# A change to a kernel

A Trainium2 kernel in raw Bass. Each change is traced through the code before it is run; then its result is given, and at the end why.

## The reference

~~~python
import numpy as np
import jax
import jax.numpy as jnp
def _softmax(x, axis=-1):
    return jax.nn.softmax(x, axis=axis)
def _gelu(x):
    return jax.nn.gelu(x, approximate=True)
def _silu(x):
    return jax.nn.silu(x)
def _sigmoid(x):
    return jax.nn.sigmoid(x)
def _layernorm(x, axis=-1, eps=1e-05):
    m = jnp.mean(x, axis=axis, keepdims=True)
    v = jnp.var(x, axis=axis, keepdims=True)
    return (x - m) / jnp.sqrt(v + eps)
def _scatter_add(tgt, idx, src, axis=0):
    return tgt.at[idx].add(src)
def _segment_sum(src, seg, n):
    return jax.ops.segment_sum(src, seg, n)
kernel_name = 'mk_macaron_d1_jaxref_r8_b32a26'
def setup_inputs(seed: int=0):
    np.random.seed(seed)
    _w = jnp.asarray
    def _L0_attn_setup():
        import jax, jax.numpy as jnp
        import numpy as np
        D_MODEL = 256
        N_HEADS = 16
        HEAD_DIM = D_MODEL // N_HEADS
        ROPE_THETA = 10000.0
        BATCH = 2
        SEQ_LEN = 256
        def _apply_rope(x):
            S = x.shape[2]
            inv_freq = 1.0 / ROPE_THETA ** (jnp.arange(0, HEAD_DIM, 2, dtype=jnp.float32) / HEAD_DIM)
            t = jnp.arange(S, dtype=jnp.float32)
            freqs = jnp.outer(t, inv_freq)
            cos = jnp.cos(freqs)
            sin = jnp.sin(freqs)
            x1 = x[..., 0::2]
            x2 = x[..., 1::2]
            rot = jnp.stack([x1 * cos - x2 * sin, x1 * sin + x2 * cos], axis=-1)
            return rot.reshape(x.shape)
        key = jax.random.key(seed)
        ks = jax.random.split(key, 5)
        scale = 1.0 / np.sqrt(D_MODEL)
        x = jax.random.normal(ks[0], (BATCH, SEQ_LEN, D_MODEL), dtype=jnp.float32)
        Wq = jax.random.normal(ks[1], (D_MODEL, D_MODEL), dtype=jnp.float32) * scale
        Wk = jax.random.normal(ks[2], (D_MODEL, D_MODEL), dtype=jnp.float32) * scale
        Wv = jax.random.normal(ks[3], (D_MODEL, D_MODEL), dtype=jnp.float32) * scale
        Wo = jax.random.normal(ks[4], (D_MODEL, D_MODEL), dtype=jnp.float32) * scale
        return {'x': x, 'Wq': Wq, 'Wk': Wk, 'Wv': Wv, 'Wo': Wo}
    _L0_attn_in = _L0_attn_setup()
    def _L0_ffn_setup():
        import jax, jax.numpy as jnp
        import numpy as np
        EPS = 1e-08
        def _bit_quant(w):
            scale = jnp.maximum(jnp.mean(jnp.abs(w)), EPS)
            w_ternary = jnp.clip(jnp.round(w / scale), -1.0, 1.0)
            return w + jax.lax.stop_gradient(w_ternary - w)
        key = jax.random.key(seed)
        k = jax.random.split(key, 5)
        emb, dff = (256, 1024)
        B, S = (4, 256)
        x = jax.random.normal(k[0], (B, S, emb), dtype=jnp.float32)
        w1 = jax.random.normal(k[1], (dff, emb), dtype=jnp.float32) * 0.02
        b1 = jax.random.normal(k[2], (dff,), dtype=jnp.float32) * 0.02
        w2 = jax.random.normal(k[3], (emb, dff), dtype=jnp.float32) * 0.02
        b2 = jax.random.normal(k[4], (emb,), dtype=jnp.float32) * 0.02
        return {'x': x, 'w1': w1, 'b1': b1, 'w2': w2, 'b2': b2}
    _L0_ffn_in = _L0_ffn_setup()
    _d = {'L0_attn_x': _L0_attn_in['x'], 'L0_attn_Wq': _L0_attn_in['Wq'], 'L0_attn_Wk': _L0_attn_in['Wk'], 'L0_attn_Wv': _L0_attn_in['Wv'], 'L0_attn_Wo': _L0_attn_in['Wo'], 'L0_ffn_w1': _L0_ffn_in['w1'], 'L0_ffn_b1': _L0_ffn_in['b1'], 'L0_ffn_w2': _L0_ffn_in['w2'], 'L0_ffn_b2': _L0_ffn_in['b2']}
    _x0 = _d['L0_attn_x']
    _d['L0_attn_x'] = jax.random.normal(jax.random.fold_in(jax.random.key(seed), 1), (16, 256, 256), dtype=_x0.dtype)
    del _x0
    return _d
def reference(L0_attn_x, L0_attn_Wq, L0_attn_Wk, L0_attn_Wv, L0_attn_Wo, L0_ffn_w1, L0_ffn_b1, L0_ffn_w2, L0_ffn_b2):
    def _L0_attn_ref(x, Wq, Wk, Wv, Wo):
        import jax, jax.numpy as jnp
        import numpy as np
        D_MODEL = 256
        N_HEADS = 16
        HEAD_DIM = D_MODEL // N_HEADS
        ROPE_THETA = 10000.0
        BATCH = 2
        SEQ_LEN = 256
        def _apply_rope(x):
            S = x.shape[2]
            inv_freq = 1.0 / ROPE_THETA ** (jnp.arange(0, HEAD_DIM, 2, dtype=jnp.float32) / HEAD_DIM)
            t = jnp.arange(S, dtype=jnp.float32)
            freqs = jnp.outer(t, inv_freq)
            cos = jnp.cos(freqs)
            sin = jnp.sin(freqs)
            x1 = x[..., 0::2]
            x2 = x[..., 1::2]
            rot = jnp.stack([x1 * cos - x2 * sin, x1 * sin + x2 * cos], axis=-1)
            return rot.reshape(x.shape)
        B, S, _ = x.shape
        q = (x @ Wq.T).reshape(B, S, N_HEADS, HEAD_DIM).transpose(0, 2, 1, 3)
        k = (x @ Wk.T).reshape(B, S, N_HEADS, HEAD_DIM).transpose(0, 2, 1, 3)
        v = (x @ Wv.T).reshape(B, S, N_HEADS, HEAD_DIM).transpose(0, 2, 1, 3)
        q = _apply_rope(q)
        k = _apply_rope(k)
        scores = jnp.einsum('bhqd,bhkd->bhqk', q, k) / np.sqrt(HEAD_DIM).astype(np.float32)
        causal = jnp.tril(jnp.ones((S, S), dtype=bool))
        scores = jnp.where(causal, scores, -jnp.inf)
        attn = jax.nn.softmax(scores, axis=-1)
        out = jnp.einsum('bhqk,bhkd->bhqd', attn, v)
        out = out.transpose(0, 2, 1, 3).reshape(B, S, N_HEADS * HEAD_DIM)
        return out @ Wo.T
    def _L0_ffn_ref(x, w1, b1, w2, b2):
        import jax, jax.numpy as jnp
        import numpy as np
        EPS = 1e-08
        def _bit_quant(w):
            scale = jnp.maximum(jnp.mean(jnp.abs(w)), EPS)
            w_ternary = jnp.clip(jnp.round(w / scale), -1.0, 1.0)
            return w + jax.lax.stop_gradient(w_ternary - w)
        w1q = _bit_quant(w1)
        w2q = _bit_quant(w2)
        h = jnp.einsum('bsd,fd->bsf', x, w1q) + b1
        h = jax.nn.gelu(h, approximate=False)
        return jnp.einsum('bsf,df->bsd', h, w2q) + b2
    x = L0_attn_x
    x = x + 0.5 * _L0_ffn_ref(_layernorm(x, axis=-1), L0_ffn_w1, L0_ffn_b1, L0_ffn_w2, L0_ffn_b2)
    x = x + _L0_attn_ref(_layernorm(x, axis=-1), L0_attn_Wq, L0_attn_Wk, L0_attn_Wv, L0_attn_Wo)
    x = x + 0.5 * _L0_ffn_ref(_layernorm(x, axis=-1), L0_ffn_w1, L0_ffn_b1, L0_ffn_w2, L0_ffn_b2)
    return x
_drawn_inputs = setup_inputs
def setup_inputs(seed=0):
    import zlib
    import numpy as np
    out = dict(_drawn_inputs(seed))
    spreads = {}
    factors = {'L0_attn_Wq': 8.0,
     'L0_attn_Wk': 8.0,
     'L0_attn_Wv': 8.0,
     'L0_attn_Wo': 8.0,
     'L0_ffn_b1': 8.0,
     'L0_ffn_b2': 200.0}
    for name, (base, spread) in spreads.items():
        noise = np.random.default_rng([zlib.crc32(name.encode()), seed]).standard_normal(out[name].shape)
        drawn = base * np.exp(spread * noise) if base else spread * noise
        out[name] = jnp.asarray(drawn.astype(out[name].dtype))
    for name, factor in factors.items():
        out[name] = (out[name] * factor).astype(out[name].dtype)
    return out
~~~

## The kernel

This version passes the check below. Parts that the changes do not touch are left out, as marked.

~~~python
import concourse.bass as bass
from concourse import mybir
from contextlib import ExitStack
import numpy as np
F32 = mybir.dt.float32
F32R = mybir.dt.float32r
BF16 = mybir.dt.bfloat16
ALU = mybir.AluOpType
ACT = mybir.ActivationFunctionType
AX = mybir.AxisListType
P = 128
BATCH, SEQ, D, F, HEADS = 16, 256, 256, 1024, 16
HD = D // HEADS
KC = D // P
FC = F // P
TILES = BATCH * SEQ // P
CT = 4
CHUNKS = TILES // CT
LAST = CHUNKS - 1
CN = CT * P
QT = SEQ // P
GROUPS = HEADS // 4
BY_ACT = (0, 2, 4)
BY_DVE = (1, 3, 5, 6, 7)
LN_EPS = 1e-5
QUANT_EPS = 1e-8
MASKED = -1e30
PARTS = 3
SPLIT = 6 * HD
ROWS = SPLIT + PARTS
def macaron_kernel(nc, x, w1t, b1, w2t, b2, wqk, wv, wo, rope_cos, rope_sin, out):
    ctx = ExitStack()
    with ctx:
        def sb(name, shape, dt=F32):
            return ctx.enter_context(nc.sbuf_tensor(name, shape, dt))
        def bank(name):
            return ctx.enter_context(nc.psum_tensor(name, [P, 512], F32))
        def sem(name):
            return ctx.enter_context(nc.semaphore(name))
        banks = [bank(f"bank{i}") for i in range(8)]
        scratch = nc.dram_tensor("qk_parts", (BATCH, PARTS, 2, 2, HD // 2, HEADS, SEQ), BF16, kind="Internal").ap()
        res = sb("res", [P, TILES, D])
        w1q = sb("w1q", [P, KC, F], F32R)
        w2q = sb("w2q", [P, FC, D], F32R)
        b1c = sb("b1c", [P, FC])
        b2h = sb("b2h", [P, D])
        wqk_hi, wqk_lo = sb("wqk_hi", [P, KC, 2 * D], F32R), sb("wqk_lo", [P, KC, 2 * D], F32R)
# ... lines 48 to 51 left out
        ident = sb("ident", [P, P])
        ident_b = sb("ident_b", [P, P], BF16)
        mask_qk = sb("mask_qk", [P, 4, P], BF16)
        mask_kq = sb("mask_kq", [P, 4, P], BF16)
        ones_mean = sb("ones_mean", [P, P])
        ones_rows = sb("ones_rows", [PARTS, SEQ], BF16)
# ... lines 58 to 73 left out
        const_ready, b2_ready = sem("const_ready"), sem("b2_ready")
        s_fold, s_fold2, s_tot, s_mean, s_thr, s_low1, s_low, s_quant = (sem(n) for n in (
            "w1_fold", "w2_fold", "w_tot", "w_mean", "w_thr", "w1_low", "w2_low", "w_quant"))
        s_whi, s_wlo = sem("s_whi"), sem("s_wlo")
        ln_stat, ln_mom, ln_rstd, xn_ready = (sem(n) for n in (
            "ln_stat", "ln_mom", "ln_rstd", "xn_ready"))
        xt_ps, xt_hi_s, xt_lo_s = sem("xt_ps"), sem("xt_hi_s"), sem("xt_lo_s")
        h_ready, g_ready, ghi_s, ghi_act, glo_s = sem("h_ready"), sem("g_ready"), sem("ghi_s"), sem("ghi_act"), sem("glo_s")
        y_ready, y_done, xb_ready = sem("y_ready"), sem("y_done"), sem("xb_ready")
        out_s = sem("out_s")
        def normaliser(pool, step, done, n, tiles):
# ... lines 85 to 98 left out
        def moments(pool, n):
            pool.wait_ge(ln_stat, CT * n + CT)
            normaliser(pool, ln_mom, ln_rstd, n, CT)
        def ln_stats(c):
            for t in range(CT):
                nc.vector.bn_stats(stats[:, t, :], res[:, CT * c + t, :]).then_inc(ln_stat, 1)
        def ln_apply(dve, c, n):
            dve.wait_ge(ln_rstd, 2 * n + 2)
            for t in range(CT):
                nc.vector.tensor_scalar(xn[:, t, :], res[:, CT * c + t, :], mean[:, t:t + 1], rstd[:, t:t + 1],
                                        ALU.subtract, ALU.mult).then_inc(xn_ready, 1)
        def transpose_x(pe, n):
            pe.wait_ge(xn_ready, CT * n + CT)
            pe.wait_ge(xt_lo_s, KC * n)
            for k in range(KC):
                for t in range(CT):
                    last = nc.tensor.transpose(banks[k][:, t * P:(t + 1) * P], xn[:, t, k * P:(k + 1) * P], ident[:])
                last.then_inc(xt_ps, 1)
        def round_xt(act, n):
            for k in range(KC):
                act.wait_ge(xt_ps, KC * n + k + 1)
                nc.scalar.copy(xt_hi[:, k, :], banks[k][:]).then_inc(xt_hi_s, 1)
        def split_xt(dve, n):
            for k in range(KC):
                dve.wait_ge(xt_hi_s, KC * n + k + 1)
                nc.vector.tensor_tensor(xt_lo[:, k, :], banks[k][:], xt_hi[:, k, :].bitcast(F32), ALU.subtract)\
                  .then_inc(xt_lo_s, 1)
        def constants(pool):
            for n, (m, value) in enumerate(((ident, 0.0), (minus_half, -0.5), (ones_mean, 1.0 / (D * F)), (ident_b, 0.0),
                                            (mask_qk, 0.0), (mask_kq, 0.0), (pad_cols, 0.0),
                                            (ones_rows, 1.0))):
                pool.memset(m[:], value).then_inc(const_ready, 1)
            pool.wait_ge(const_ready, 8)
            pool.memset(pad_cols[:, 0:1], 1.0).then_inc(const_ready, 1)
            for m in (ident, ident_b):
                pool.affine_select(out=m[:], in_=m[:], compare_op=ALU.not_equal, fill=1.0, base=0,
                                   pattern=[[-1, P]], channel_multiplier=1).then_inc(const_ready, 1)
            pool.affine_select(out=mask_qk[:], in_=mask_qk[:], compare_op=ALU.is_ge, fill=MASKED, base=0,
                               pattern=[[0, 4], [-1, P]], channel_multiplier=1).then_inc(const_ready, 1)
            pool.affine_select(out=mask_kq[:], in_=mask_kq[:], compare_op=ALU.is_ge, fill=MASKED, base=0,
                               pattern=[[0, 4], [1, P]], channel_multiplier=-1).then_inc(const_ready, 1)
        def feed_forward(phase):
            base = phase * CHUNKS
            norm = phase * (CHUNKS + 1)
            h_bank, y_bank = banks[2:6], banks[6:8]
            with nc.sbuf_tensor(f"g{phase}", [P, FC, CN], F32) as g, \
                    nc.sbuf_tensor(f"g_hi{phase}", [P, FC, CN], F32R) as g_hi, \
                    nc.sbuf_tensor(f"g_lo{phase}", [P, FC, CN], F32R) as g_lo, ExitStack() as staging:
                if phase == 0:
                    def st(name, shape):
                        return staging.enter_context(nc.sbuf_tensor(name, shape, F32))
                    w1f, w2f, b2f = st("w1f", [P, KC, F]), st("w2f", [P, FC, D]), st("b2f", [P, D])
                    wqk_f, wv_f, wo_f = st("wqk_f", [P, KC, 2 * D]), st("wv_f", [P, KC, D]), st("wo_f", [P, KC, D])
                    raw = [w1f[:].rearrange("p c f -> p (c f)"), w2f[:].rearrange("p c f -> p (c f)")]
                    tern = [w1q[:].rearrange("p c f -> p (c f)"), w2q[:].rearrange("p c f -> p (c f)")]
                    att_weights = ((wqk_hi, wqk_lo, wqk_f, wqk), (wv_hi, wv_lo, wv_f, wv), (wo_hi, wo_lo, wo_f, wo))
                block = staging.enter_context(nc.Block())
                def threshold(m):
                    nc.vector.wait_ge(s_mean, m + 1)
                    nc.vector.tensor_scalar(thr[:, m, 0:1], y_bank[m][:, 0:1], QUANT_EPS, 0.5, ALU.max, ALU.mult).then_inc(s_thr, 1)
                    nc.vector.wait_ge(s_thr, 2 * m + 1)
                    nc.vector.tensor_scalar(thr[:, m, 1:2], thr[:, m, 0:1], -1.0, None, ALU.mult).then_inc(s_thr, 1)
                @block.sync
                def _(sp):
                    if phase == 0:
                        def load_x(c):
                            sp.dma_start(res[:, bass.ts(c, CT), :], x[bass.ts(c, CN), :].rearrange("(t p) d -> p t d", p=P))\
                              .then_inc(x_in, 16)
# ... lines 167 to 180 left out
                    else:
                        with sp.Fori(0, CHUNKS) as c:
                            sp.wait_ge(y_done, CT * (base + c) + CT + 2)
                            sp.dma_start(out[bass.ts(c, CN), :].rearrange("(t p) d -> p t d", p=P), res[:, bass.ts(c, CT), :])\
                              .then_inc(out_s, 16)
# ... lines 186 to 198 left out
                    def residual(c):
                        pool.wait_ge(xn_ready, CT * (norm + c) + CT)
                        pool.tensor_tensor(res[:, bass.ts(c, CT), :], res[:, bass.ts(c, CT), :],
                                           b2h[:].unsqueeze(1).broadcast_to([P, CT, D]), ALU.add).then_inc(xb_ready, 1)
# ... lines 203 to 213 left out
                def _(dve):
                    if phase == 0:
                        dve.sem_inc(y_done, 2)
                        dve.wait_ge(x_in, 16)
                        ln_stats(0)
                        for k in range(KC):
                            dve.wait_ge(w1_in[k], 16)
                            nc.vector.tensor_reduce(wsum[:, 16 * k:16 * k + 16], w1f[:, k, :].rearrange("p (a b) -> p a b", b=64),
                                                    AX.X, ALU.add, apply_absolute_value=True).then_inc(s_fold, 1)
                        dve.wait_ge(s_fold, 2)
                        nc.vector.tensor_reduce(wtot[:, 0:1], wsum[:], AX.X, ALU.add).then_inc(s_tot, 1)
                        ln_apply(dve, 0, 0)
                        threshold(0)
                        for half in range(2):
# ... lines 228 to 232 left out
                            nc.vector.scalar_tensor_tensor(w1q[:, :, f], w1f[:, :, f], thr[:, 0, 0:1], w1q[:, :, f].bitcast(F32),
                                                           ALU.is_gt, ALU.subtract).then_inc(s_quant, 1)
                            if half == 0:
                                split_xt(dve, 0)
                                dve.wait_ge(s_fold2, 4)
                                nc.vector.tensor_reduce(wtot[:, 1:2], wsum2[:], AX.X, ALU.add).then_inc(s_tot, 1)
                        threshold(1)
                    def low_part(gc, f):
                        if f in BY_ACT:
                            dve.wait_ge(ghi_act, len(BY_ACT) * gc + BY_ACT.index(f) + 1)
                        else:
                            dve.wait_ge(ghi_s, len(BY_DVE) * gc + BY_DVE.index(f) + 1)
                        nc.vector.tensor_tensor(g_lo[:, f, :], g[:, f, :], g_hi[:, f, :].bitcast(F32), ALU.subtract)\
                          .then_inc(glo_s, 1)
                    def ternary_w2(k):
                        piece = slice(k * 512, (k + 1) * 512)
                        dve.wait_ge(s_low, k + 1)
                        nc.vector.scalar_tensor_tensor(tern[1][:, piece], raw[1][:, piece], thr[:, 1, 0:1],
                                                       tern[1][:, piece].bitcast(F32), ALU.is_gt, ALU.subtract)\
                          .then_inc(s_quant, 1)
                    def chunk(c, following):
                        gc, n = c + base, c + norm + 1
                        first = phase == 0 and isinstance(c, int) and c == 0
                        if following is not None:
                            if phase == 0 and (first or not isinstance(c, int)):
                                dve.wait_ge(x_in, 16 * c + 32)
                            ln_stats(following)
                        for f in range(FC):
                            if f in BY_DVE:
                                dve.wait_ge(g_ready, 4 + FC * gc + f + 1)
                                nc.vector.tensor_copy(g_hi[:, f, :], g[:, f, :]).then_inc(ghi_s, 1)
                            if f > 0:
                                if first and f % 2 == 1:
                                    ternary_w2(f // 2)
                                low_part(gc, f - 1)
                        low_part(gc, FC - 1)
                        if following is not None:
                            ln_apply(dve, following, n)
                        dve.wait_ge(xb_ready, gc + 1)
                        for t in range(CT):
                            if t == 2 and following is not None:
                                split_xt(dve, n)
                            dve.wait_ge(y_ready, CT * gc + t + 1)
                            nc.vector.scalar_tensor_tensor(res[:, CT * c + t, :], y_bank[t % 2][:, 0:D], 0.5,
                                                           res[:, CT * c + t, :], ALU.mult, ALU.add).then_inc(y_done, 1)
                    if phase == 0:
                        chunk(0, 1)
                    with dve.Fori(1 - phase, LAST) as c:
                        chunk(c, c + 1)
                    chunk(LAST, 0 if phase == 0 else None)
                    dve.wait_ge(y_done, CT * (base + CHUNKS) + 2)
                @block.scalar
                def _(act):
                    act.preload_act_table(ACT.Gelu)
                    if phase == 0:
                        act.sem_inc(g_ready, 4)
                        with nc.allow_non_contiguous_dma(reason="b1 is 4 KiB in all"):
                            act.dma_start(b1c[:], b1.rearrange("(c p) -> p c", p=P)).then_inc(bias_in, 16)
                        act.dma_start(b2f[:], b2.partition_broadcast(P)).then_inc(bias_in, 16)
                    def chunk(c, more):
                        gc = c + base
                        for f in range(FC):
                            act.wait_ge(h_ready, FC * gc + f + 1)
                            nc.scalar.activation(g[:, f, :], h_bank[f % 4][:], ACT.Gelu, bias=b1c[:, f:f + 1]).then_inc(g_ready, 1)
                            if f - 1 in BY_ACT:
                                act.wait_ge(g_ready, 4 + FC * gc + f)
                                nc.scalar.copy(g_hi[:, f - 1, :], g[:, f - 1, :]).then_inc(ghi_act, 1)
                        if more:
                            round_xt(act, c + norm + 1)
                    if phase == 0:
                        act.wait_ge(w2_in, 32)
                        for k in range(4):
                            nc.scalar.activation(g[:, k, :], raw[1][:, k * 512:(k + 1) * 512], ACT.Abs,
                                                 accum_out=wsum2[:, k:k + 1]).then_inc(s_fold2, 1)
                        round_xt(act, 0)
                        act.wait_ge(attw_in, 80)
                        for hi, _, full, _ in att_weights:
                            nc.scalar.copy(hi[:], full[:]).then_inc(s_whi, 1)
                        act.wait_ge(bias_in, 32)
                        act.wait_ge(s_fold2, 4)
                    with act.Fori(0, LAST) as c:
                        chunk(c, True)
                    chunk(LAST, phase == 0)
                @block.tensor
                def _(pe):
                    def chunk(c, more):
                        gc = c + base
                        n = c + norm
                        first = phase == 0 and isinstance(c, int) and c == 0
                        pe.wait_ge(xt_hi_s, KC * n + KC)
                        pe.wait_ge(xt_lo_s, KC * n + KC)
                        for f in range(FC):
                            if f == FC // 2 and first:
                                pe.wait_ge(s_quant, 2)
                            pe.wait_ge(g_ready, FC * gc + f + 1)
                            for i, (k, part) in enumerate((k, part) for part in (xt_hi, xt_lo) for k in range(KC)):
                                last = nc.tensor.matmul(h_bank[f % 4][:], w1q[:, k, f * P:(f + 1) * P], part[:, k, :],
                                                        start=i == 0, stop=i == 2 * KC - 1)
                            last.then_inc(h_ready, 1)
                        for t in range(CT):
                            if t == 2 and more:
                                transpose_x(pe, n + 1)
                            if t == 0 and first:
                                pe.wait_ge(s_quant, 3)
                            pe.wait_ge(y_done, CT * gc + t + 1)
                            for f in range(FC):
                                if t == 0 and first:
                                    pe.wait_ge(s_quant, 3 + f // 2)
                                if t == 0:
                                    pe.wait_ge(glo_s, FC * gc + f + 1)
                                for part in (g_hi, g_lo):
                                    last = nc.tensor.matmul(y_bank[t % 2][:, 0:D], part[:, f, t * P:(t + 1) * P], w2q[:, f, :],
                                                            start=f == 0 and part is g_hi, stop=f == FC - 1 and part is g_lo)
                            last.then_inc(y_ready, 1)
                    if phase == 0:
                        pe.wait_ge(const_ready, 13)
                        for m in range(2):
                            pe.wait_ge(s_tot, m + 1)
                            nc.tensor.matmul(y_bank[m][:, 0:1], ones_mean[:], wtot[:, m:m + 1], start=True, stop=True)\
                              .then_inc(s_mean, 1)
                            if m == 0:
                                transpose_x(pe, 0)
                        pe.wait_ge(s_quant, 1)
                        chunk(0, True)
                    with pe.Fori(1 - phase, LAST) as c:
                        chunk(c, True)
                    chunk(LAST, phase == 0)
        feed_forward(0)
        with nc.sbuf_tensor("v_all", [P, TILES, D], F32) as v_all, ExitStack() as heads:
            q6, k6 = ([heads.enter_context(nc.sbuf_tensor(f"{n}6_{p}", [ROWS, HEADS, SEQ], BF16)) for p in range(2)] for n in "qk")
            v_pad = [heads.enter_context(nc.sbuf_tensor(f"v_pad{p}", [P, QT, HEADS, 32], F32)) for p in range(2)]
            loaded = [[sem(f"att_loaded{p}{h}") for h in range(2)] for p in range(2)]
            before = project(nc, heads, sem, banks, scratch, res, v_all, wqk_hi, wqk_lo, wv_hi, wv_lo, cos_t, sin_t, ident, ident_b,
                    stats, normaliser, mean, rstd, xn, xt_hi, xt_lo, q6, k6, v_pad, loaded, pad_cols, ones_rows)
            attend(nc, before, sem, banks, scratch, res, v_all, wo_hi, wo_lo, ident, ident_b, mask_qk, mask_kq, q6, k6, v_pad, loaded,
                   CHUNKS + 1, moments, ln_stats, ln_apply, transpose_x, round_xt, split_xt)
        feed_forward(1)
Q_RUNS = ((0, 0, 2), (2, 0, 3), (5, 0, 1))
K_RUNS = ((0, 0, 3), (3, 0, 1), (4, 0, 2))
LOADS = 16 * (len(Q_RUNS) + len(K_RUNS))
def load_heads(sp, scratch, q6, k6, loaded, at, par, half):
    heads = slice(8 * half, 8 * half + 8)
    for buf, qk, runs in ((q6, 0, Q_RUNS), (k6, 1, K_RUNS)):
        for slot, part, n in runs:
            sp.dma_start(buf[par][slot * HD:(slot + n) * HD, heads, :].rearrange("r h s -> r (h s)"),
                         scratch[at, part:part + n, qk, :, :, heads, :].rearrange("a e d h s -> (a e d) (h s)")
                         if n == 1 else scratch[at, part:part + n, qk, :, :, heads, :].rearrange("a e d h s -> a (e d) (h s)"))\
              .then_inc(loaded[par][half], 16)
def project(nc, ctx, sem, banks, scratch, res, v_all, wqk_hi, wqk_lo, wv_hi, wv_lo, cos_t, sin_t, ident, ident_b,
            stats, normaliser, mean, rstd, xn, xt_hi, xt_lo, q6, k6, v_pad, loaded, pad_cols, ones_rows):
    (stat_s, mom_s, rstd_s, xn_s, xt_ps, hi_s, lo_s, qk_ready, v_ready, rope_s, rot_s, top_s,
     rest_s, mid_s, low_s, v_done, ones_in) = (sem("qkv_" + n) for n in (
        "stat", "mom", "rstd", "xn", "xt_ps", "hi", "lo", "qk_ready", "v_ready", "rope", "rot", "top",
        "rest", "mid", "low", "v_done", "ones_in"))
    stored = [sem(f"qkv_stored{p}") for p in range(2)]
    xt_bank, qk_bank, v_bank = banks[0], (banks[1:3], banks[3:5]), banks[5:7]
    PAIRS = BATCH // 2
    def steady(eng, body):
        for b in range(2):
            body(b, b, 0)
        with eng.Fori(1, PAIRS - 2) as i:
            for k in range(2):
                body(2 * i + k, k, i)
        for b in range(BATCH - 4, BATCH):
            body(b, b % 2, b // 2)
    def known(b, least, most):
        return not isinstance(b, int) or least <= b <= most
    def four(name):
        return ctx.enter_context(nc.sbuf_tensor(name, [P, 2, 2 * SEQ], F32))
    by_cos, by_sin, rot, rest = four("by_cos"), four("by_sin"), four("rot"), [four(f"rest{p}") for p in range(2)]
    parts = [ctx.enter_context(nc.sbuf_tensor(f"parts{p}", [P, PARTS, 2, 2 * SEQ], BF16)) for p in range(2)]
    xt = [(xt_hi[:, :, k * SEQ:(k + 1) * SEQ], xt_lo[:, :, k * SEQ:(k + 1) * SEQ]) for k in range(2)]
    xt_view = xt_bank[:].rearrange("p (k n) -> p k n", k=KC)
    def project_vector(dve):
        def statistics(pair):
            for t in range(CT):
                nc.vector.bn_stats(stats[:, t, :], res[:, CT * pair + t, :]).then_inc(stat_s, 1)
        def normalise(b, par, pair):
            dve.wait_ge(rstd_s, 2 * pair)
            for t in range(QT):
                n = QT * par + t
                nc.vector.tensor_scalar(xn[:, n, :], res[:, QT * b + t, :], mean[:, n:n + 1], rstd[:, n:n + 1],
                                        ALU.subtract, ALU.mult).then_inc(xn_s, 1)
        def low_xt(b, par):
            dve.wait_ge(hi_s, b - 1)
            nc.vector.tensor_tensor(xt[par][1], xt_view, xt[par][0].bitcast(F32), ALU.subtract).then_inc(lo_s, 1)
        def take_rest(b, par):
            for t in range(2):
                dve.wait_ge(top_s, 2 * b + t + 1)
                nc.vector.tensor_tensor(rest[par][:, t, :], rot[:, t, :], parts[par][:, 0, t, :], ALU.subtract).then_inc(rest_s, 1)
        def rotate(b, par):
            for t in range(2):
                dve.wait_ge(qk_ready, 2 * b + t + 1)
                q = qk_bank[par][t][:].rearrange("p (e s) -> p e s", e=2)
                nc.vector.tensor_tensor(by_cos[:, t, :].rearrange("p (e s) -> p e s", e=2), q,
                                        cos_t[:].unsqueeze(1).broadcast_to([P, 2, SEQ]), ALU.mult)
                for e in range(2):
                    last = nc.vector.tensor_tensor(by_sin[:, t, e * SEQ:(e + 1) * SEQ], q[:, 1 - e, :], sin_t[:, e, :], ALU.mult)
                last.then_inc(rope_s, 1)
        def body(b, par, pair):
            if known(b, 1, BATCH):
                take_rest(b - 1, 1 - par)
            if known(b, 1, BATCH - 2):
                low_xt(b + 1, 1 - par)
            rotate(b, par)
            if isinstance(b, int) and b == 0:
                normalise(2, 0, 1)
            if known(b, 0, BATCH - 4):
                normalise(b + 3, 1 - par, pair + 1 + par)
            if par == 0 and known(b, 0, BATCH - 6):
                statistics(pair + 2)
        statistics(1)
        steady(dve, body)
        take_rest(BATCH - 1, 1)
    def project_gpsimd(pool):
        def moments(pair):
            pool.wait_ge(stat_s, CT * pair)
            normaliser(pool, mom_s, rstd_s, pair - 1, CT)
        def low(b, par):
            for t in range(2):
                pool.wait_ge(mid_s, 2 * b + t + 1)
                pool.tensor_tensor(parts[par][:, 2, t, :], rest[par][:, t, :], parts[par][:, 1, t, :], ALU.subtract).then_inc(low_s, 1)
        def body(b, par, pair):
            for t in range(2):
                pool.wait_ge(rope_s, 2 * b + t + 1)
                pool.tensor_tensor(rot[:, t, :], by_cos[:, t, :], by_sin[:, t, :], ALU.add).then_inc(rot_s, 1)
            if known(b, 1, BATCH):
                low(b - 1, 1 - par)
            if par == 0 and known(b, 0, BATCH - 6):
                moments(pair + 2)
        moments(1)
# ... lines 464 to 466 left out
        def round_xt(b, par):
            act.wait_ge(xt_ps, b - 1)
            nc.scalar.copy(xt[par][0], xt_view).then_inc(hi_s, 1)
        def middle(b, par):
            for t in range(2):
                act.wait_ge(rest_s, 2 * b + t + 1)
                nc.scalar.copy(parts[par][:, 1, t, :], rest[par][:, t, :]).then_inc(mid_s, 1)
        def body(b, par, pair):
            if known(b, 1, BATCH - 2):
                round_xt(b + 1, 1 - par)
            if known(b, 1, BATCH):
                middle(b - 1, 1 - par)
            act.wait_ge(v_ready, b + 1)
            nc.scalar.copy(v_all[:, bass.ts(b, QT), :].rearrange("p t d -> p (t d)"), v_bank[par][:]).then_inc(v_done, 1)
            if known(b, 2, BATCH):
                act.wait_ge(stored[par], 16 * pair)
            for t in range(2):
                act.wait_ge(rot_s, 2 * b + t + 1)
                nc.scalar.copy(parts[par][:, 0, t, :], rot[:, t, :]).then_inc(top_s, 1)
# ... lines 486 to 490 left out
    def project_tensor(pe):
        def transpose_x(b, par):
            pe.wait_ge(xn_s, QT * (b - 1))
            if known(b, 3, BATCH):
                pe.wait_ge(lo_s, b - 2)
            for k in range(KC):
                for t in range(QT):
                    last = nc.tensor.transpose(xt_bank[:, k * SEQ + t * P:k * SEQ + (t + 1) * P],
                                               xn[:, QT * par + t, k * P:(k + 1) * P], ident[:])
            last.then_inc(xt_ps, 1)
        passes = [(k, a, w) for a, w in ((0, 0), (0, 1), (1, 0)) for k in range(KC)]
        def body(b, par, pair):
# ... lines 503 to 507 left out
            for t in range(2):
                if known(b, 2, BATCH):
                    pe.wait_ge(rope_s, 2 * (b - 2) + t + 1)
                for e in range(2):
                    for n, (k, a, w) in enumerate(passes):
                        last = nc.tensor.matmul(qk_bank[par][t][:, e * SEQ:(e + 1) * SEQ],
                                                (wqk_hi, wqk_lo)[w][:, k, (2 * t + e) * P:(2 * t + e + 1) * P],
                                                xt[par][a][:, k, :], start=n == 0, stop=n == len(passes) - 1)
# ... lines 516 to 518 left out
            for t in range(QT):
                for n, (k, a, w) in enumerate(passes):
                    last = nc.tensor.matmul(v_bank[par][:, t * D:(t + 1) * D], xt[par][a][:, k, t * P:(t + 1) * P],
                                            (wv_hi, wv_lo)[w][:, k, :], start=n == 0, stop=n == len(passes) - 1)
            last.then_inc(v_ready, 1)
            if isinstance(b, int) and b == 1:
                transpose_x(2, 0)
        steady(pe, body)
    def project_sync(sp):
        def store(b, par):
            sp.wait_ge(low_s, 2 * b + 2)
            sp.dma_start(scratch[b].rearrange("j q e d h s -> (d h) (j q e) s"),
                         parts[par][:].rearrange("p j q (e s) -> p (j q e) s", e=2)).then_inc(stored[par], 16)
# ... lines 532 to 547 left out
def attend(nc, before, sem, banks, scratch, res, v_all, wo_hi, wo_lo, ident, ident_b, mask_qk, mask_kq, q6, k6, v_pad, loaded,
           following, moments, ln_stats, ln_apply, transpose_x, round_xt, split_xt):
    U = 3 * GROUPS
    HALF = HEADS // 2
# ... lines 552 to 558 left out
    with ExitStack() as ctx:
        def sb(name, shape, dt=F32):
            return ctx.enter_context(nc.sbuf_tensor(name, shape, dt))
# ... lines 562 to 572 left out
        def schedule(S, T, MAX, MT, PV, OT, ANT, WO, NEXT, loop):
            def group(b, g):
                if b.last:
                    NEXT(g)
                for u in range(3):
                    if not b.last:
                        S(b + 1, g, u)
                    T(b, g, u)
                    if u == 1 and g == 2 and not b.last:
                        MT(b + 1, 0)
                    if u == 1 and g == 0:
                        MT(b, 1)
                if not b.last and g % 2 == 1:
                    MAX(b + 1, g // 2)
                if g > 0:
                    PV(b, g - 1)
                elif b.second:
                    PV(b - 1, GROUPS - 1)
                if b.second and g == 2:
                    ANT(b - 1)
                if g > 1:
                    OT(b, g - 2)
                elif b.second:
                    OT(b - 1, g + 2)
                if b.second and g == 3:
                    WO(b - 1)
            first = Batch(0, 0)
            for g in range(GROUPS):
                for u in range(3):
                    S(first, g, u)
                if g % 2 == 1:
                    MAX(first, g // 2)
                if g == 2:
                    MT(first, 0)
            for g in range(GROUPS):
                group(first, g)
            with loop(0, (BATCH - 4) // 2) as i:
                for k in range(2):
# ... lines 611 to 621 left out
        def nothing(*_):
            pass
        @block.sync
        def _(sp):
            def T(b, g, u):
                if u == 2 and g % 2 == 1 and b.refill:
                    sp.wait_ge(t_ready, U * b.at + 3 * g + 3)
                    load_heads(sp, scratch, q6, k6, loaded, b.at + 2, b.par, g // 2)
            def MT(b, half):
                sp.wait_ge(mt_sb, 2 * b.at + half + 1)
                for j in range(PARTS):
                    sp.dma_start(q6[b.par][SPLIT + j:SPLIT + j + 1, HALF * half:HALF * half + HALF, :],
                                 mt[half][j * HALF:(j + 1) * HALF, :]).then_inc(m_loaded[b.par][half], 16)
            project_sync(sp)
            schedule(nothing, T, nothing, MT, nothing, nothing, nothing, nothing, nothing, sp.Fori)
        @block.gpsimd
        def _(pool):
            def pad(b):
                pool.tensor_copy(v_pad[b.par][:, :, :, 0:HD],
                                 v_all[:, bass.ts(b.at, QT), :].rearrange("p t (h e) -> p t h e", e=HD)).then_inc(vp_ready, 1)
            def MAX(b, half):
                n = 5 * (2 * b.at + half)
                pool.wait_ge(s_done, U * b.at + 6 * half + 6)
                pool.tensor_tensor(neg[:], zero[:], mx[:, half, :, :], ALU.subtract).then_inc(max_s, 1)
                if b.second or half:
                    pool.wait_ge(mt_ps, 2 * b.at + half)
                pool.tensor_tensor(m_parts[:, :, 0, :], zero[:], mx[:, half, :, :], ALU.subtract).then_inc(max_s, 1)
# ... lines 649 to 653 left out
                pool.tensor_tensor(m_parts[:, :, 2, :], neg_rest[:], m_parts[:, :, 1, :], ALU.subtract).then_inc(max_s, 1)
                if not b.second:
                    if half == 0:
                        pool.wait_ge(v_done, BATCH)
                    pad(b + half)
            def PV(b, g):
                if g == GROUPS - 1 and b.refill:
                    pool.wait_ge(pv_done, GROUPS * b.at + GROUPS)
                    pad(b + 2)
            def NEXT(g):
                if g == 0:
                    moments(pool, following)
# ... lines 666 to 672 left out
        def _(dve):
            def S(b, g, u):
                dve.wait_ge(s_ready, U * b.at + 3 * g + u + 1)
                if g % 2 == 0 and u == 0 and (b.second or g):
                    if b.second:
                        dve.wait_ge(max_s, 10 * (b.at - 1) + 5 * (g // 2) + 2)
                r = s_ring[(3 * g + u) % 2][:]
                h = 4 * (g % 2)
                if u == 0:
                    o, i = mx[:, g // 2, 0, h:h + 4], r.rearrange("p (h k) -> p h k", h=4)
                else:
                    o, i = mx[:, g // 2, 1, h + 2 * u - 2:h + 2 * u], r.rearrange("p (h k) -> p h k", h=2)
                nc.vector.tensor_reduce(o, i, AX.X, ALU.max).then_inc(s_done, 1)
            def OT(b, g):
                dve.wait_ge(turned, GROUPS * b.at + g + 1)
                o = turn_bank[:, 0:QT * P].rearrange("p (t j e) -> p t j e", t=QT, j=4)
                nc.vector.reciprocal(rden[:], o[:, :, :, HD]).then_inc(den_s, 1)
                dve.wait_ge(den_s, GROUPS * b.at + g + 1)
                if g == 0 and b.second:
                    dve.wait_ge(att_ps, b.at)
                nc.vector.tensor_tensor(att[:, :, 4 * HD * g:4 * HD * (g + 1)].rearrange("p t (j e) -> p t j e", j=4),
                                        o[:, :, :, 0:HD], rden[:].unsqueeze(3).broadcast_to([P, QT, 4, HD]), ALU.mult)\
                  .then_inc(normed, 1)
            def ANT(b):
                dve.wait_ge(att_hi_s, b.at + 1)
                nc.vector.tensor_tensor(att_lo[:].rearrange("p k s -> p (k s)"), out_bank[:],
                                        att_hi[:].rearrange("p k s -> p (k s)").bitcast(F32), ALU.subtract).then_inc(att_lo_s, 1)
            def WO(b):
                dve.wait_ge(wo_ready, b.at + 1)
                nc.vector.tensor_tensor(res[:, bass.ts(b.at, QT), :], out_bank[:].rearrange("p (t d) -> p t d", t=QT),
                                        res[:, bass.ts(b.at, QT), :], ALU.add).then_inc(wo_done, 1)
            def NEXT(g):
                if g == 0:
                    dve.wait_ge(wo_done, 2)
                    ln_stats(0)
                if g == 1:
                    ln_apply(dve, 0, following)
                if g == 3:
                    split_xt(dve, following)
# ... lines 712 to 715 left out
        def _(act):
            def T(b, g, u):
                if u == 0 and (b.second or g >= 2):
                    act.wait_ge(pv_done, GROUPS * b.at + g - 1)
                act.wait_ge(t_ready, U * b.at + 3 * g + u + 1)
                nc.scalar.activation(probs[g % 2][:, 512 * u:512 * u + 512], t_ring[(3 * g + u) % 2][:], ACT.Exp, scale=0.25)\
                  .then_inc(t_done, 1)
            def PV(b, g):
                act.wait_ge(pv_done, GROUPS * b.at + g + 1)
                if b.second or g >= 2:
                    act.wait_ge(turned, GROUPS * b.at + g - 1)
                nc.scalar.copy(o_sb[g % 2], o_bank[g % 2][:, 0:SEQ]).then_inc(o_copied, 1)
            def MT(b, half):
                act.wait_ge(mt_ps, 2 * b.at + half + 1)
                if b.second:
                    act.wait_ge(m_loaded[1 - b.par][half], 48 * b.before)
                nc.scalar.copy(mt[half][:], turn_bank[0:PARTS * HALF, 0:SEQ // 2].bitcast(BF16)).then_inc(mt_sb, 1)
            def ANT(b):
                act.wait_ge(att_ps, b.at + 1)
                nc.scalar.copy(att_hi[:].rearrange("p k s -> p (k s)"), out_bank[:]).then_inc(att_hi_s, 1)
            def NEXT(g):
                if g == 3:
                    round_xt(act, following)
            project_scalar(act)
            act.preload_act_table(ACT.Exp)
            schedule(nothing, T, nothing, MT, PV, nothing, ANT, nothing, NEXT, act.Fori)
        @block.tensor
        def _(pe):
            def S(b, g, u):
                n = 3 * g + u
                if g % 2 == 0 and u == 0:
                    pe.wait_ge(loaded[b.par][g // 2], LOADS * b.turn)
                if b.second or n >= 2:
                    pe.wait_ge(s_done, U * b.at + n - 1)
                r = s_ring[n % 2]
                q, k = q6[b.par], k6[b.par]
                if u == 0:
                    nc.tensor.matmul(r[:], ident_b[:], mask_qk[:].rearrange("p a k -> p (a k)"), start=True, stop=False,
                                     skip_group_check=True)
                    for j in range(4):
                        h = 4 * g + j
                        last = nc.tensor.matmul(r[:, j * P:(j + 1) * P], q[0:SPLIT, h, 0:P], k[0:SPLIT, h, 0:P],
                                                start=False, stop=j == 3, skip_group_check=True)
                else:
                    nc.tensor.matmul(r[:].rearrange("p (a k) -> p a k", a=2)[:, :, P:SEQ], ident_b[:], mask_qk[:, 0:2, :],
                                     start=True, stop=False, skip_group_check=True)
                    for j in range(2):
                        h = 4 * g + 2 * u - 2 + j
                        last = nc.tensor.matmul(r[:, j * SEQ:(j + 1) * SEQ], q[0:SPLIT, h, P:SEQ], k[0:SPLIT, h, :],
                                                start=False, stop=j == 1, skip_group_check=True)
                last.then_inc(s_ready, 1)
            def T(b, g, u):
                n = 3 * g + u
                if g % 2 == 0 and u == 0:
                    pe.wait_ge(m_loaded[b.par][g // 2], 48 * b.turn)
                if b.second or n >= 2:
                    pe.wait_ge(t_done, U * b.at + n - 1)
                if not b.second and n == 0:
                    pe.wait_ge(rope_s, 2 * BATCH)
                r = t_ring[n % 2]
                q, k = q6[b.par], k6[b.par]
                if u < 2:
                    nc.tensor.matmul(r[:].rearrange("p (a q) -> p a q", a=2)[:, :, 0:P], ident_b[:], mask_kq[:, 0:2, :],
                                     start=True, stop=False, skip_group_check=True)
                    for j in range(2):
                        h = 4 * g + 2 * u + j
                        last = nc.tensor.matmul(r[:, j * SEQ:(j + 1) * SEQ], k[0:ROWS, h, 0:P], q[0:ROWS, h, :],
                                                start=False, stop=j == 1, skip_group_check=True)
                else:
                    nc.tensor.matmul(r[:], ident_b[:], mask_kq[:].rearrange("p a k -> p (a k)"), start=True, stop=False,
                                     skip_group_check=True)
                    for j in range(4):
                        h = 4 * g + j
                        last = nc.tensor.matmul(r[:, j * P:(j + 1) * P], k[0:ROWS, h, P:SEQ], q[0:ROWS, h, P:SEQ],
                                                start=False, stop=j == 3, skip_group_check=True)
                last.then_inc(t_ready, 1)
            def PV(b, g):
                pe.wait_ge(t_done, U * b.at + 3 * g + 3)
                if g == 0:
                    pe.wait_ge(vp_ready, b.at + 1)
                if b.second or g >= 2:
                    pe.wait_ge(o_copied, GROUPS * b.at + g - 1)
                for j in range(4):
                    nc.tensor.matmul(o_bank[g % 2][32 * j:32 * j + 32, 0:SEQ], v_pad[b.par][:, 0, 4 * g + j, :],
                                     probs[g % 2][:, j * SEQ:(j + 1) * SEQ], start=True, stop=False, skip_group_check=True)
                for j in range(4):
                    last = nc.tensor.matmul(o_bank[g % 2][32 * j:32 * j + 32, P:SEQ], v_pad[b.par][:, 1, 4 * g + j, :],
                                            probs[g % 2][:, 4 * SEQ + j * P:4 * SEQ + (j + 1) * P], start=False, stop=True,
                                            skip_group_check=True)
                last.then_inc(pv_done, 1)
            def OT(b, g):
                pe.wait_ge(o_copied, GROUPS * b.at + g + 1)
                if b.second or g >= 1:
                    pe.wait_ge(normed, GROUPS * b.at + g)
                if g == 0 and not b.last:
                    pe.wait_ge(mt_sb, 2 * b.at + 3)
                if g == 2 and not b.last:
                    pe.wait_ge(mt_sb, 2 * b.at + 4)
                for t in range(QT):
                    last = nc.tensor.transpose(turn_bank[:, t * P:(t + 1) * P], o_sb[g % 2][:, t * P:(t + 1) * P], ident[:])
                last.then_inc(turned, 1)
            def MT(b, half):
                pe.wait_ge(max_s, 10 * b.at + 5 * half + 5)
                if b.second:
                    pe.wait_ge(normed, GROUPS * (b.at - 1) + 2 * half)
                else:
                    pe.wait_ge(*((mt_sb, 1) if half else (v_done, BATCH)))
                for t in range(QT):
                    last = nc.tensor.transpose(turn_bank[:, t * P // 2:(t + 1) * P // 2].bitcast(BF16),
                                               m_parts[:, t, :, :].rearrange("p a h -> p (a h)"), ident_b[:])
                last.then_inc(mt_ps, 1)
            def ANT(b):
                pe.wait_ge(normed, GROUPS * b.at + GROUPS)
                if b.second:
                    pe.wait_ge(wo_done, b.at)
                for k in range(KC):
                    for t in range(QT):
                        last = nc.tensor.transpose(out_bank[:, k * SEQ + t * P:k * SEQ + (t + 1) * P],
                                                   att[:, t, k * P:(k + 1) * P], ident[:])
                last.then_inc(att_ps, 1)
            def WO(b):
                pe.wait_ge(att_lo_s, b.at + 1)
                passes = [(k, a, w) for a, w in ((att_hi, wo_hi), (att_hi, wo_lo), (att_lo, wo_hi)) for k in range(KC)]
                for t in range(QT):
                    for n, (k, a, w) in enumerate(passes):
                        last = nc.tensor.matmul(out_bank[:, t * D:(t + 1) * D], a[:, k, t * P:(t + 1) * P], w[:, k, :],
                                                start=n == 0, stop=n == len(passes) - 1)
                last.then_inc(wo_ready, 1)
            def NEXT(g):
                if g == 2:
                    pe.wait_ge(s_done, U * BATCH)
                    transpose_x(pe, following)
            project_tensor(pe)
            pe.wait_ge(rope_s, 2 * BATCH - 2)
            schedule(S, T, nothing, MT, PV, OT, ANT, WO, NEXT, pe.Fori)
class Batch:
    def __init__(self, at, par):
        self.at, self.par = at, par
    def __add__(self, n):
        return Batch(self.at + n, (self.par + n) % 2)
    def __sub__(self, n):
        return Batch(self.at - n, (self.par - n) % 2)
    @property
    def known(self):
        return isinstance(self.at, int)
    @property
    def turn(self):
        return self.at // 2 + 1 if self.known else (self.at - self.par) // 2 + 1
    @property
    def second(self):
        return not self.known or self.at >= 1
    refill = property(lambda self: not self.known or self.at < BATCH - 2)
    last = property(lambda self: self.known and self.at == BATCH - 1)
    @property
    def before(self):
        return (self.at + 1) // 2 if self.known else (self.at + self.par) // 2
def kernel(**inputs):
    import concourse.bacc as bacc
    from concourse.bass_utils import run_bass_kernel_spmd
    nc = bacc.Bacc("TRN2", target_bir_lowering=False, num_devices=1)
    freq = (1.0 / np.float32(10000.0) ** (np.arange(0, HD, 2, dtype=np.float32) / np.float32(HD))).astype(np.float32)
    angle = np.outer(np.arange(SEQ, dtype=np.float32), freq).astype(np.float32)
    cos, sin = np.cos(angle), np.sin(angle)
    def by_row(w):
        return np.asarray(w).T.reshape(D, HEADS, HD // 2, 2).transpose(0, 3, 2, 1).reshape(D, D)
# ... lines 881 to 893 left out
    args = [nc.dram_tensor(n, a.shape, mybir.dt.from_np(a.dtype), kind="ExternalInput").ap() for n, a in arrays.items()]
    out = nc.dram_tensor("out", (BATCH * SEQ, D), F32, kind="ExternalOutput").ap()
# ... lines 896 to 899 left out
~~~

## The check

Each version is built for the chip and then run in the instruction-level simulator with its race detector on. The run must end, and the outputs must be finite and agree with the reference within bounds. A version can fail by a data race, a semaphore race, a deadlock, NaN or inf, wrong values, a read of memory that it has not written, or a refusal by the build. The simulator fills memory that was never written with NaN and refuses most reads of bytes that still belong to an earlier tile. The race detector takes semaphore waits and drains, with what follows from them, as order. Queue order serves between TensorE's matmuls and transposes, except in the row-tile case below; on another engine it does not order a compute instruction's write after an earlier compute instruction's read, whatever the distance. It also counts as data races, when nothing orders them, two engines on one PSUM bank and 32-partition quadrant, reads included; two matmuls from different row tiles of one tiling mode into one bank and quadrant; and two Pool instructions in which different Q7 cores both read or both write the same 16 partitions, the cores being counted from each operand's start partition. A wait on an engine's compute instruction covers its earlier compute instructions. Most reads of SBUF or PSUM bytes last written under another tensor's name are refused, padding included.

## Change 1, to the kernel above

~~~diff
--- before.py
+++ after.py
@@ -775,19 +775,15 @@
                 r = t_ring[n % 2]
                 q, k = q6[b.par], k6[b.par]
                 if u < 2:
-                    nc.tensor.matmul(r[:].rearrange("p (a q) -> p a q", a=2)[:, :, 0:P], ident_b[:], mask_kq[:, 0:2, :],
-                                     start=True, stop=False, skip_group_check=True)
                     for j in range(2):
                         h = 4 * g + 2 * u + j
                         last = nc.tensor.matmul(r[:, j * SEQ:(j + 1) * SEQ], k[0:ROWS, h, 0:P], q[0:ROWS, h, :],
-                                                start=False, stop=j == 1, skip_group_check=True)
+                                                start=j == 0, stop=j == 1, skip_group_check=True)
                 else:
-                    nc.tensor.matmul(r[:], ident_b[:], mask_kq[:].rearrange("p a k -> p (a k)"), start=True, stop=False,
-                                     skip_group_check=True)
                     for j in range(4):
                         h = 4 * g + j
                         last = nc.tensor.matmul(r[:, j * P:(j + 1) * P], k[0:ROWS, h, P:SEQ], q[0:ROWS, h, P:SEQ],
-                                                start=False, stop=j == 3, skip_group_check=True)
+                                                start=j == 0, stop=j == 3, skip_group_check=True)
                 last.then_inc(t_ready, 1)
             def PV(b, g):
                 pe.wait_ge(t_done, U * b.at + 3 * g + 3)
~~~

### Trace

1. The hunks, in order.
   - In `T(b, g, u)` for `u < 2`, the matmul of `ident_b` by `mask_kq[:, 0:2, :]` into columns 0:128 and 256:384 of `t_ring[n % 2]` is gone.
   - The two k·q matmuls there now carry `start=j == 0`.
   - For `u == 2`, the matmul of `ident_b` by all of `mask_kq` into the 512 columns is gone.
   - The four k·q matmuls there carry `start=j == 0`.
   - No semaphore, increment or shape changes. `mask_kq` is still built, but nothing printed reads it now.

2. Does the new start flag keep the sums apart? For u = 0, j = 0 writes columns 0:256 with start, which clears the bits of the whole 2 KiB bank in the quadrants written and overwrites. j = 1 writes columns 256:512 without start, where the bits are clear, so it overwrites. The Trainium skill's PSUM page gives this as a working idiom for groups on disjoint columns. For u = 2, j = 0 takes 0:128 and j = 1, 2, 3 take 128:256, 256:384 and 384:512, all on clear bits. Output partitions are 0:128 each time. Every column is written, and no stale sum of the bank's previous user is added.

3. Do the waits still cover the first write of the bank? They stand ahead of the branch: `m_loaded` at g even and u = 0, `t_done, U * b.at + n - 1`, and `rope_s, 2 * BATCH` at the very first n = 0.
   - At batch 0, n = 2, `t_done >= 1` says the Exp of n = 0 has read bank 0 of the ring.
   - At batch 5, n = 0, `t_done >= 59` covers unit 58, the last user of that ring slot.
   - At batch 15, n = 11, the value is 190, so the activation of unit 189 is done.
   
   The removed matmul carried no increment, and `last.then_inc(t_ready, 1)` still counts one per unit. Counting and bank order are unchanged.

4. Operands: k and q are bf16 on rows 0:99, as before, and the output fits one bank. The instructions kept are legal by the same shapes. No new name is read.

5. What did the removed matmul supply? `mask_kq` is filled with `MASKED` where `compare_op=ALU.is_ge` fails for q - p, with `pattern=[[0, 4], [1, P]], channel_multiplier=-1`. So key p above query q got -1e30. In the u < 2 units keys are 0:128 and the first 128 columns of each head are queries 0:128, the diagonal block. In u = 2 both are 128:256, the other diagonal block. Is the causal mask applied later? `activation(probs..., t_ring..., ACT.Exp, scale=0.25)` applies none, and `PV` multiplies all of `probs` by `v_pad`. Nothing printed masks again, so future keys inside both diagonal blocks now enter numerator and denominator.

6. Are the wrong weights merely finite? The maximum is taken in `S`, which still uses `mask_qk`, so it covers causal keys only. Its negative comes in through rows `SPLIT + j` of `q6`, set against the ones rows of `k6`. Each unmasked entry is therefore exp(0.25 · (s - causal max)), and a future key may have s above that max.

7. Sizes: normalised x has variance 1. `Wq` is drawn at 1/16 and then multiplied by 8, so its spread is 0.5. q has spread sqrt(256) · 0.5 = 8, k likewise, and rope keeps norms. A 16-term dot product has spread 8 · 8 · 4 = 256, and 64 after the factor 0.25. For query 0 the max is its own single score s00, and the difference to a future key has spread about 90. fp32 exp overflows above about 88.7. With 127 future keys in that block, 16 heads and 16 batches, arguments of 150 and more are certain to occur, so `probs` gets inf.

8. What follows from inf in `probs`? In `PV` the columns of `v_pad` are v, a 1.0 for the denominator, and padding; `pad_cols` is 0.0 but for its first column. The lines that copy it into `v_pad` are left out. The denominator column alone gives inf, and the v columns give inf of mixed sign, with NaN where signs meet. `reciprocal` of inf is 0, and 0 · inf in the `ALU.mult` of `OT` is NaN. That goes into `att`, then through `ANT` and `WO` into `res`, and reaches `out` after the second feed-forward.

9. Could another failure come first? Steps 2 to 4 leave no race, hang or refusal. The left-out parts of `MAX` and `schedule` are not touched by the change. Wrong finite values do occur in rows where no exponent overflows, but the overflow begins in the first unit of batch 0, where query 0 lies.

10. Forecast: the removal takes away the only causal mask on the transposed scores, while the subtracted maximum stays causal. Exp overflows, and inf and NaN reach the output. Finite wrong values rank second, and would be the result only if the exponential saturated to a finite number.

Verdict before the run: it produces NaN or inf (chance of passing: 2 in 100).

### Result

The version produced NaN or inf.

~~~text
NonfiniteError: dt.float32@bank2_set:[[512, 128], [1, 512]]_acted has 96 nonfinite elements, 0.146484375%
~~~

## Why change 1 failed

Another version passed the same check. Against the failing version (the hunks that bear on the fault; one other is left out):

~~~diff
--- before.py
+++ after.py
@@ -775,15 +781,19 @@
                 r = t_ring[n % 2]
                 q, k = q6[b.par], k6[b.par]
                 if u < 2:
+                    nc.tensor.matmul(r[:].rearrange("p (a q) -> p a q", a=2)[:, :, 0:P], ident_b[:], mask_kq[:, 0:2, :],
+                                     start=True, stop=False, skip_group_check=True)
                     for j in range(2):
                         h = 4 * g + 2 * u + j
                         last = nc.tensor.matmul(r[:, j * SEQ:(j + 1) * SEQ], k[0:ROWS, h, 0:P], q[0:ROWS, h, :],
-                                                start=j == 0, stop=j == 1, skip_group_check=True)
+                                                start=False, stop=j == 1, skip_group_check=True)
                 else:
+                    nc.tensor.matmul(r[:], ident_b[:], mask_kq[:].rearrange("p a k -> p (a k)"), start=True, stop=False,
+                                     skip_group_check=True)
                     for j in range(4):
                         h = 4 * g + j
                         last = nc.tensor.matmul(r[:, j * P:(j + 1) * P], k[0:ROWS, h, P:SEQ], q[0:ROWS, h, P:SEQ],
-                                                start=j == 0, stop=j == 3, skip_group_check=True)
+                                                start=False, stop=j == 3, skip_group_check=True)
                 last.then_inc(t_ready, 1)
             def PV(b, g):
                 pe.wait_ge(t_done, U * b.at + 3 * g + 3)
~~~

The message reports 96 nonfinite values in the activated image of `bank2`, 96 of 128 · 512 = 65536, which is 0.146484375%. The likely place is the Exp in `T`, which reads `t_ring`. The binding of `t_ring` to banks is left out, so the unit is not pinned.

The failing version dropped the matmuls of `ident_b` by `mask_kq`, the only printed causal mask on the transposed scores. `S` still adds `mask_qk`, so the maximum subtracted through rows `SPLIT + j` of `q6` covers causal keys only. A future key in a diagonal block then enters as exp(0.25 · (s − causal max)). With `Wq` and `Wk` at spread 8 / 16 = 0.5, q and k have spread 8, a 16-term dot product 256, and a quarter of it 64. For query 0 the difference to a future key has spread about 64 · 1.41 = 90. fp32 exp overflows near 88.7, so inf appears.

The hunk shown cures it: the mask matmul has `start=True` and the score matmuls `start=False`, so -1e30 is added before Exp and those entries become 0. The deciding rule is the code's softmax arithmetic; the message gives the nonfinite check.

A chip would be harmed too (not run): future keys get weight in the softmax whether its exp returns inf or a large finite number.

The trace in hindsight. Steps 5 to 7 decided it: causal mask gone, maximum still causal, exponent spread about 90 against 88.7. Recounted: the `t_done` values 1, 59 and 190, the 99 rows, and the spreads 0.5, 8, 256 and 64 all hold. The result settles step 10's doubt about saturation: the simulator's exp did give nonfinite values. Step 8's path from inf to NaN in `out` was not run, since the message names an activation on a bank; it also leans on left-out copies of `pad_cols`. Step 6's ones rows of `k6` rest on left-out loads. Step 9's "first unit of batch 0" is not confirmed, as the ring's banks are left out.

To carry over. When a mask is removed from scores whose softmax maximum is computed in a separate masked pass, check that every exponent stays at or below zero; with scaled-up weights, estimate the spread of score minus maximum against the fp32 exp limit near 88.7.
